# A change to a kernel

A Trainium2 kernel in raw Bass. Each change is traced through the code before it is run; then its result is given, and at the end why.

## The inputs

From the reference program:

~~~python
kernel_name = 'mk_perceiver_d1_seqx_r8_4dff60'
~~~

The reference program's inputs, by name, type and shape:

~~~text
x: float32 [64, 64, 128]
ctx_1024: float32 [64, 128, 128]
L0_xattn_Wq: float32 [128, 128]
L0_xattn_bq: float32 [128]
L0_xattn_Wk: float32 [128, 128]
L0_xattn_bk: float32 [128]
L0_xattn_Wv: float32 [128, 128]
L0_xattn_bv: float32 [128]
L0_xattn_Wo: float32 [128, 128]
L0_xattn_bo: float32 [128]
L0_xattn_gamma: float32 [128]
L0_xattn_beta: float32 [128]
L0_attn_Wq: float32 [128, 128]
L0_attn_bq: float32 [128]
L0_attn_Wk: float32 [128, 128]
L0_attn_bk: float32 [128]
L0_attn_Wv: float32 [128, 128]
L0_attn_bv: float32 [128]
L0_attn_Wo: float32 [128, 128]
L0_attn_bo: float32 [128]
L0_ffn_shared_w1: float32 [512, 128]
L0_ffn_shared_w2: float32 [128, 512]
L0_ffn_experts_w1: float32 [8, 512, 128]
L0_ffn_experts_w2: float32 [8, 128, 512]
L0_ffn_gate_w: float32 [8, 128]
~~~

## The kernel

This version passes the check below. Parts that the changes do not touch are left out, as marked.

~~~python
import numpy as np
import concourse.bass as bass
from concourse import mybir
from contextlib import ExitStack
F32 = mybir.dt.float32
F16 = mybir.dt.float16
BF16 = mybir.dt.bfloat16
U32 = mybir.dt.uint32
I32 = mybir.dt.int32
ALU = mybir.AluOpType
ACT = mybir.ActivationFunctionType
AX = mybir.AxisListType
B, S, SK, D = 64, 64, 128, 128
HEADS = 16
HD = D // HEADS
P = 128
EPS = 1e-5
E, HID = 8, 512
# ... lines 19 to 25 stand in the diff
CB = 4
GROUPS = 4
JH = 4
UNITS = PAIRS * GROUPS
VW = 2 * HD + 1
NE = E + 1
CH = HID // P
# ... lines 33 to 40 stand in the diff
BU = CH // 2
T = B * S
REGION = T + BR
ROW = D + 2
BLOCKS = -(-((2 * T + E * (BR - 1)) // BR) // 8) * 8
LB = 8
N0 = BEFORE * CH
N1 = N0 + BLOCKS * BU
NU = N1 + (FG - BEFORE) * CH
NOWHERE = 1 << 20
ROWS = ["xbq", "xbk", "xbv", "xbo", "abq", "abk", "abv", "abo", "gamma", "beta"]
MATS = ["xWq", "xWk", "xWv", "xWo", "aWq", "aWk", "aWv", "aWo"]
# ... lines 53 to 61 left out
GATE_STEPS = 9
# ... lines 63 to 69 left out
WSCALE = 256.0
# ... lines 71 to 75 left out
def need(eng, sem, value):
    if not isinstance(value, int) or value > 0:
        eng.wait_ge(sem, value)
def perceiver(nc, x, ctx, mats, rows, sw1, sw2, ew1, ew2, gate_w, out):
    es = ExitStack()
    with es:
        def sb(name, shape, dt=F32):
            return es.enter_context(nc.sbuf_tensor(name, shape, dt))
        def sem(name):
            return es.enter_context(nc.semaphore(name))
        attention = ExitStack()
        def asb(name, shape, dt=F32):
            return attention.enter_context(nc.sbuf_tensor(name, shape, dt))
        x_all = sb("x_all", [P, NT, D])
        x2T_hi = sb("x2T_hi", [P, NT * P], F16)
        x2T_lo = sb("x2T_lo", [P, NT * P], F16)
# ... lines 92 to 98 stand in the diff
        minus_half = sb("minus_half", [P, 2])
# ... lines 100 to 106 stand in the diff
        gateT = vec[:, len(ROWS):len(ROWS) + E]
        gate_hi = sb("gate_hi", [P, E], F16)
        gate_lo = sb("gate_lo", [P, E], F16)
        iota8 = sb("iota8", [P, E])
        before = sb("before", [P, P], F16)
        ones16 = sb("ones16", [P, P], F16)
        region = sb("region", [P, E])
        block_no = sb("block_no", [1, BLOCKS + 1])
        block_no_i = sb("block_no_i", [1, BLOCKS + 1], I32)
        fills = sb("fills", [1, T // BR])
        fills_i = sb("fills_i", [1, T // BR], I32)
# ... lines 118 to 123 stand in the diff
        W2_hi = sb("W2_hi", [P, NE * HID], F16)
        W2_lo = sb("W2_lo", [P, NE * HID], F16)
        lg = sb("lg", [P, NT, E])
        top = sb("top", [P, NT, 8])
        idx = sb("idx", [P, NT, 8], U32)
        idxf = sb("idxf", [P, NT, 2])
        g12 = sb("g12", [P, NT, 2])
        gtmp = sb("gtmp", [P, NT])
        chosen = [sb(f"chosen{n}", [P, NT, E], F16) for n in range(2)]
        either = sb("either", [P, NT, E], F16)
        row_at = sb("row_at", [P, NT, E])
        row_pick = sb("row_pick", [P, NT, E])
        row_f = sb("row_f", [P, NT, 2])
        row_no = sb("row_no", [P, 2, NT], U32)
        per_tile = sb("per_tile", [P, 2, E], F16)
        load = sb("load", [1, E])
        fill = sb("fill", [1, E, T // BR])
# ... lines 141 to 156 left out
        mat_in = asb("mat_in", [P, len(MATS), D])
        WT = asb("WT", [P, len(MATS), D])
# ... lines 159 to 169 left out
        V_hi = [asb(f"V_hi{r}", [P, CB * HEADS // 2, VW], F16) for r in range(2)]
        V_lo = [asb(f"V_lo{r}", [P, CB * HEADS // 2, VW], F16) for r in range(2)]
# ... lines 172 to 198 left out
        h32 = [sb(f"h32_{r}", [P, U_N]) for r in range(RING)]
        h_hi = [sb(f"h_hi{r}", [P, U_N], F16) for r in range(RING)]
        h_lo = [sb(f"h_lo{r}", [P, U_N], F16) for r in range(RING)]
        xrow = [sb(f"xrow{r}", [P, BT, ROW]) for r in range(LB)]
# ... lines 203 to 209 stand in the diff
        T_ps = bank[0:2]
        M_ps = bank[2:4]
        PV_ps = bank[4:6]
        X_ps = bank[6:8]
        XB = {n: X_ps[b] for n, _, _, b in MISC}
        W_ps = bank[2:6]
        G_ps = X_ps[0]
# ... lines 217 to 223 stand in the diff
        setup_pe, setup_ev, setup_dve = sem("setup_pe"), sem("setup_ev"), sem("setup_dve")
        mm = {n: sem(f"mm_{n}") for n in SLOT_OF}
        ev = {n: sem(f"ev_{n}") for n in SLOT_OF}
        m_done, max_done = sem("m_done"), sem("max_done")
        t_done, exp_done = sem("t_done"), sem("exp_done")
        v_done, norm_done, norm_step = sem("v_done"), sem("norm_done"), sem("norm_step")
        p_hi_done, p_lo_dve, p_lo_pool = sem("p_hi_done"), sem("p_lo_dve"), sem("p_lo_pool")
        q_ready, k_hi_ready, v_hi_ready = sem("q_ready"), sem("k_hi_ready"), sem("v_hi_ready")
        qm_hi_ready, qlo_full, qm_lo_ready = sem("qm_hi_ready"), sem("qlo_full"), sem("qm_lo_ready")
        LN = ["x", "y", "x1", "x2"]
        stat = {n: sem(f"stat_{n}") for n in LN}
        vpe_done = {n: sem(f"vpe_{n}") for n in LN}
        rstd_done = {n: sem(f"rstd_{n}") for n in LN}
        normed = {n: sem(f"normed_{n}") for n in LN}
        xb_done, yg_done, x1_done, x1b_done = sem("xb_done"), sem("yg_done"), sem("x1_done"), sem("x1b_done")
        x2_done = ev["z"]
        sm_max, nbias_done, p2_done, rrs_done = sem("sm_max"), sem("nbias_done"), sem("p2_done"), sem("rrs_done")
        x2T_hi_done = sem("x2T_hi_done")
        wt_pe, wt_hi, wt_lo = sem("wt_pe"), sem("wt_hi"), sem("wt_lo")
        lg_ev, gate_step, gate_exp = sem("lg_ev"), sem("gate_step"), sem("gate_exp")
        u_done, silu_done, hhi_done, hlo_done = sem("u_done"), sem("silu_done"), sem("hhi_done"), sem("hlo_done")
        d_done, y_done = sem("d_done"), sem("y_done")
        picked, placed, padded = sem("picked"), sem("placed"), sem("padded")
        table, tables_ready = sem("table"), sem("tables_ready")
        row_step, rows_full, block_seen = sem("row_step"), sem("rows_full"), sem("block_seen")
        listed_done = sem("listed_done")
# ... lines 250 to 256 stand in the diff
        x_v = x.rearrange("(t two) s d -> (two s) t d", two=2)
        out_v = out.rearrange("(t two) s d -> (two s) t d", two=2)
        ctx_v = ctx.rearrange("b k d -> k b d")
        def two_tiles(h):
            return slice(2 * h, 2 * h + 2) if isinstance(h, int) else bass.ds(h * 2, 2)
        def one_tile(h, t):
# ... lines 263 to 270 stand in the diff
                step(i * 2 + 1, 1)
            for h in range(HALVES - 2, HALVES + 2):
                step(h, h % 2)
        def beside(h, s):
            return s if isinstance(h, int) and h == PART_STEP else None
        def weights_at(h, s):
            n = h * UNITS + s - WEIGHTS_FROM if isinstance(h, int) else -1
# ... lines 278 to 288 left out
        def low_part(eng, h, s):
            eng.wait_ge(p_hi_done, UNITS * h + s + 1)
            need(eng, v_done, UNITS * h + s - 3)
            eng.tensor_tensor(p_lo[:, s % 4, :], p32[:, s % 2, :], p_hi[:, s % 4, :],
                              ALU.subtract).then_inc(low_of(h, s)[0], 1)
        def bank_free(eng, name, h):
            at = [n for n, *_ in MISC].index(name)
            own = MISC[at][3]
            for back in list(range(at - 1, -1, -1)) + list(range(len(MISC) - 1, at, -1)):
                n, _, rel, b = MISC[back]
                hh = h + rel - (1 if back > at else 0)
                if b == own and runs(n, hh):
                    eng.wait_ge(ev[n], 1 if n in ONCE else (hh + 1) * (2 if n == "z" else 1))
                    return
        def one(n):
# ... lines 304 to 321 stand in the diff
                load(i * 2 + 1, 1)
            for n in range(2 * NE):
                e = n // 2
                w = ((ew1, ew2)[n % 2][e] if e < E else (sw1, sw2)[n % 2])
                need(sp, wt_pe, n - 3)
                sp.dma_start(w_in[:, n % 4, :, :],
                             w.rearrange("(c p) d -> p c d", p=P) if n % 2 == 0 else w.rearrange("d (c h) -> d c h", h=P)
                             ).then_inc(w_loaded[n % 4], 16)
            sp.wait_ge(consts_pool, CONSTS)
            sp.dma_start(listed[E * REGION:E * REGION + BR, :].rearrange("(a p) d -> p a d", p=P),
                         padding[:, :, :]).then_inc(padded, 16)
            sp.wait_ge(tables_ready, 3)
            for e in range(E):
                first = sp.value_load(pad0[0:1, e:e + 1], min_val=0, max_val=E * REGION - BR)
                sp.dma_start(listed[bass.ds(first, BR), :].rearrange("(a p) d -> p a d", p=P),
                             padding[:, :, :]).then_inc(padded, 16)
            sp.wait_ge(padded, 16 * (E + 1))
            sp.wait_ge(listed_done, 16 * 2 * NT)
            def fetch(i):
                for b in range(LB):
                    need(sp, scattered[b % RING], i * (32 * LB // RING) + 32 * (b // RING - 1))
                    first = sp.value_load(row0[0:1, one(i * LB + b)], min_val=0, max_val=E * REGION)
                    sp.dma_start(xrow[b][:, :, :], listed[bass.ds(first, BR), :].rearrange("(a p) d -> p a d", p=P)
                                 ).then_inc(loaded[b], 16)
            fetch(0)
            with sp.Fori(1, BLOCKS // LB) as i:
                fetch(i)
            for r in range(RING):
# ... lines 350 to 359 stand in the diff
                if g >= BEFORE:
                    sp.wait_ge(y_done, BEFORE + BLOCKS + g - BEFORE + 1)
                sp.dma_start(out_v[:, tiles, :], x_all[:, tiles, :]).then_inc(stored, 16)
            sp.wait_ge(stored, 16 * FG)
        @block.gpsimd
        def _(pool):
            pool.dma_start(gate_in[:, :], gate_w).then_inc(gate_loaded, 16)
            pool.memset(ident[:, :], 0.0).then_inc(consts_pool, 1)
            pool.memset(head_sel[:, :, :], 1.0).then_inc(consts_pool, 1)
            pool.memset(causal[:, :], 0.0).then_inc(consts_pool, 1)
            pool.wait_ge(consts_pool, 3)
            pool.affine_select(out=ident[:, :], in_=ident[:, :], compare_op=ALU.not_equal, fill=1.0, base=0,
                               pattern=[[-1, P]], channel_multiplier=1).then_inc(consts_pool, 1)
            pool.affine_select(out=head_sel[:, :, :], in_=head_sel[:, :, :], compare_op=ALU.is_ge, fill=0.0, base=0,
                               pattern=[[-JH * HD, GROUPS], [-HD, JH]], channel_multiplier=1).then_inc(consts_pool, 1)
            pool.affine_select(out=causal[:, :], in_=causal[:, :], compare_op=ALU.is_ge, fill=MASKED, base=0,
                               pattern=[[-1, P]], channel_multiplier=1).then_inc(consts_pool, 1)
            pool.wait_ge(consts_pool, 6)
            pool.affine_select(out=head_sel[:, :, :], in_=head_sel[:, :, :], compare_op=ALU.is_ge, fill=0.0,
                               base=HD - 1, pattern=[[JH * HD, GROUPS], [HD, JH]],
                               channel_multiplier=-1).then_inc(consts_pool, 1)
            pool.wait_ge(consts_pool, 7)
# ... lines 382 to 412 stand in the diff
                need(pool, normed[n], h * 2)
                pool.tensor_tensor(vpe[:, i, :], mv[:, i, :, 1], eps2[:, :], ALU.add).then_inc(vpe_done[n], 1)
                pool.wait_ge(vpe_done[n], h + 1)
                pool.tensor_tensor(rstd[:, i, :], vpe[:, i, :], minus_half[:, :], ALU.pow).then_inc(rstd_done[n], 1)
            def send(part, m):
# ... lines 418 to 423 left out
                pool.indirect_dma_start(out=listed[:, :], out_offset=bass.IndirectOffsetOnAxis(ap=row_no[:, n, t:t + 1], axis=0),
                                        in_=rows_of[:, t, n, :], in_offset=None).then_inc(listed_done, 16)
            sent = [0]
            def step(h, r):
                for s in range(UNITS):
# ... lines 429 to 436 left out
                    if s == 3 and valid(h + 1):
# ... lines 438 to 440 left out
                        pool.tensor_tensor(q_lo[:, :], q32[:, :], q_hi[:, :], ALU.subtract).then_inc(qlo_full, 1)
                        pool.wait_ge(qlo_full, h + 2)
                        need(pool, t_done, UNITS * h)
                        pool.tensor_tensor(qm_lo[1 - r][:, :, :, :],
                                           q_lo[:, :].rearrange("p (b q) -> p b q", q=S).unsqueeze(2).broadcast_to([P, CB, JH, S]),
                                           head_mask[:, :].unsqueeze(1).unsqueeze(3).broadcast_to([P, CB, JH, S]),
                                           ALU.mult).then_inc(qm_lo_ready, 1)
                    if s == 4 and valid(h - 1):
                        root("y", h - 1)
                        pool.wait_ge(normed["y"], (h - 1) * 2 + 2)
                        pool.tensor_tensor(yg[:, :, :], yn[:, :, :],
                                           bcast[:, 2:3, :].broadcast_to([P, 2, D]), ALU.mult).then_inc(yg_done, 1)
# ... lines 453 to 456 left out
                        pool.tensor_tensor(x1[1 - r][:, :, :], yg[:, :, :], xb[:, :, :], ALU.add).then_inc(x1_done, 1)
                    if s == 5 and valid(h - 1):
                        root("x1", h - 1)
                        pool.wait_ge(x1_done, h)
                        pool.tensor_tensor(x1b[1 - r][:, :, :], x1[1 - r][:, :, :],
                                           bcast[:, 1:2, :].broadcast_to([P, 2, D]), ALU.add).then_inc(x1b_done, 1)
                    if s == 0 and valid(h - 3):
                        root("x2", h - 3)
                    if s == 7 and valid(h):
                        pool.wait_ge(x_in, (h + 1) * 16)
# ... lines 467 to 474 stand in the diff
            for m in range(2 * (PARTS[1][1] - PARTS[1][0])):
                send(1, m)
            def scatter(i):
                for b in range(LB):
                    pool.wait_ge(y_done, i * LB + BEFORE + b + 1)
                    need(pool, block_seen, i * LB + b)
                    pool.tensor_tensor(wait_mark[:, :], eps2[:, 0:1], eps2[:, 0:1], ALU.add).then_inc(block_seen, 1)
                    for t in range(BT):
                        pool.indirect_dma_start(out=results[:, :],
                                                out_offset=bass.IndirectOffsetOnAxis(ap=xrow[b][:, t, D:D + 1].bitcast(U32), axis=0),
                                                in_=y_sb[b % RING][:, t, :], in_offset=None,
                                                bounds_check=2 * T - 1, oob_is_err=False).then_inc(scattered[b % RING], 16)
            scatter(0)
# ... lines 488 to 510 stand in the diff
            def weights_hi(n):
                act.wait_ge(wt_pe, n + 1)
                dst = (W1_hi, W2_hi)[n % 2]
                act.activation(dst[:, n // 2 * HID:n // 2 * HID + HID], W_ps[n % 4][:, :], ACT.Copy, scale=WSCALE).then_inc(wt_hi, 1)
            def second_weight(part):
                tiles = slice(*PARTS[part])
                act.wait_ge(gate_step, GATE_STEPS * part + 1)
                act.activation(gtmp[:, tiles], g12[:, tiles, 0], ACT.Exp).then_inc(gate_exp, 1)
            def evacuate(name, h, dst, src, func=ACT.Copy, **kw):
                act.wait_ge(mm[name], h + 1)
                act.activation(dst, src, func, **kw).then_inc(ev[name], 1)
            def step(h, r):
                a, b, c, d = h + 1, h - 1, h - 2, h - 3
                for s in range(UNITS):
# ... lines 525 to 587 left out
                    if s == 6 and valid(d):
                        act.wait_ge(mm["x2T"], d + 1)
                        act.activation(x2T_hi[:, half_cols(d)], XB["x2T"][:, 0:2 * P], ACT.Copy).then_inc(x2T_hi_done, 1)
# ... lines 591 to 597 left out
            def unit(n, k):
                act.wait_ge(u_done, n + 1)
                need(act, hlo_done, n - RING + 1)
                act.activation(h32[k % RING][:, :], U_ps[k % RING][:, :], ACT.Silu, scale=1.0 / WSCALE).then_inc(silu_done, 1)
                act.wait_ge(silu_done, n + 1)
                need(act, d_done, n - RING + 1)
                act.activation(h_hi[k % RING][:, :], h32[k % RING][:, :], ACT.Copy).then_inc(hhi_done, 1)
            def block_in(j, b):
                act.wait_ge(xT_pe, j + 1)
                if not isinstance(j, int) or j > 1:
                    act.wait_ge(u_done, j * BU + (N0 - 2 * BU + BU))
                act.activation(xT_hi[b % 2][:, :], X_ps[b % 2][:, 0:BR], ACT.Copy).then_inc(xT_hi_done, 1)
            def routed(i, end):
                for b in range(LB):
                    for q in range(BU):
# ... lines 613 to 619 stand in the diff
            second_weight(1)
            for n in range(EARLY * CH, N0):
                if n == N0 - BU:
                    block_in(0, 0)
                unit(n, n)
            routed(0, False)
            with act.Fori(1, BLOCKS // LB - 1) as i:
                routed(i, False)
            routed(BLOCKS // LB - 1, True)
            for n in range(N1, NU):
# ... lines 630 to 647 stand in the diff
                dve.memset(scratch[:, 2 * i:2 * i + 1], 0.0)
                for t in range(2):
                    dve.bn_stats(st[:, i, t, :], src[:, t, :]).then_inc(stat[n], 1)
                dve.wait_ge(stat[n], h * 4 + 2)
# ... lines 652 to 654 left out
            def normalise(n, h, src, dst):
                i = LN.index(n)
                dve.wait_ge(rstd_done[n], h + 1)
                dve.wait_ge(stat[n], h * 4 + 4)
                for t in range(2):
                    dve.tensor_scalar(dst[:, t, :], src[:, t, :], mv[:, i, t, 0:1], rstd[:, i, t:t + 1],
                                      ALU.subtract, ALU.mult).then_inc(normed[n], 1)
            def weights_lo(n):
                dve.wait_ge(wt_hi, n + 1)
                part = slice(n // 2 * HID, n // 2 * HID + HID)
                dve.scalar_tensor_tensor((W1_lo, W2_lo)[n % 2][:, part], W_ps[n % 4][:, :], WSCALE, (W1_hi, W2_hi)[n % 2][:, part],
                                         ALU.mult, ALU.subtract).then_inc(wt_lo, 1)
            def route(part, stage):
# ... lines 668 to 670 left out
                base = GATE_STEPS * part
# ... lines 672 to 734 left out
            def step(h, r):
# ... lines 736 to 828 left out
            def unit(n, k):
                dve.wait_ge(hhi_done, n + 1)
                need(dve, d_done, n - RING + 1)
                dve.tensor_tensor(h_lo[k % RING][:, :], h32[k % RING][:, :], h_hi[k % RING][:, :],
                                  ALU.subtract).then_inc(hlo_done, 1)
            def block_in(j, b):
                dve.wait_ge(xT_hi_done, j + 1)
                dve.tensor_tensor(xT_lo[b % 2][:, :], X_ps[b % 2][:, 0:BR], xT_hi[b % 2][:, :],
                                  ALU.subtract).then_inc(xT_lo_done, 1)
            def block_out(i, b):
                dve.wait_ge(d_done, i * (LB * BU) + N0 + b * BU + BU)
                need(dve, scattered[b % RING], i * (32 * LB // RING) + 32 * (b // RING))
                for t in range(BT):
                    last = dve.tensor_scalar(y_sb[b % RING][:, t, :], Y_ps[b % 2][:, t * D:t * D + D],
                                             xrow[b][:, t, D + 1:D + 2], None, ALU.mult)
                last.then_inc(y_done, 1)
            def shared_out(g):
                dve.wait_ge(d_done, (g + 1) * CH if g < BEFORE else N1 + (g - BEFORE + 1) * CH)
                tiles = x_all[:, g * GT:g * GT + GT, :]
# ... lines 848 to 858 stand in the diff
                tiles = x_all[:, g * GT:g * GT + GT, :]
                dve.tensor_tensor(tiles, tiles, buf[:, 0, :, :], ALU.add).then_inc(routed_added, 1)
            def routed(i, first, end):
                for b in range(LB):
                    for q in range(BU):
# ... lines 864 to 870 stand in the diff
                                block_out(i if b else i - 1, (b - 1) % LB)
            def shared_before(first, end):
                for n in range(first, end):
# ... lines 874 to 882 stand in the diff
                route(1, stage)
            dve.wait_ge(table, 1)
            dve.tensor_tensor(fill[:, :, :], load[:, :].unsqueeze(2).broadcast_to([1, E, T // BR]),
                              fills[:, :].unsqueeze(1).broadcast_to([1, E, T // BR]), ALU.is_gt).then_inc(table, 1)
            dve.tensor_tensor(pad0[:, :], load[:, :], region[0:1, :], ALU.add).then_inc(tables_ready, 1)
            dve.wait_ge(table, 2)
            dve.tensor_reduce(nblocks[:, :], fill[:, :, :], AX.X, ALU.add).then_inc(table, 1)
            dve.wait_ge(table, 3)
            dve.tensor_tensor(t88[:, :, :], nblocks[:, :].unsqueeze(1).broadcast_to([1, E, E]), upto[:, :, :],
                              ALU.mult).then_inc(table, 1)
            dve.wait_ge(table, 4)
            dve.tensor_reduce(last_block[:, :], t88[:, :, :], AX.X, ALU.add).then_inc(table, 1)
            dve.wait_ge(table, 5)
            dve.tensor_tensor(passed[:, :, :], block_no[:, :].unsqueeze(2).broadcast_to([1, BLOCKS + 1, E]),
                              last_block[:, :].unsqueeze(1).broadcast_to([1, BLOCKS + 1, E]), ALU.is_ge).then_inc(table, 1)
            dve.wait_ge(table, 6)
            dve.tensor_reduce(b_exp[:, :], passed[:, :, :], AX.X, ALU.add).then_inc(table, 1)
            dve.tensor_tensor(t408[:, :, :], passed[:, :, :], nblocks[:, :].unsqueeze(1).broadcast_to([1, BLOCKS + 1, E]),
                              ALU.mult).then_inc(table, 1)
            dve.wait_ge(table, 8)
            dve.tensor_reduce(b_first[:, :], t408[:, :, :], AX.X, ALU.add).then_inc(table, 1)
            dve.tensor_scalar(w_col[:, :], b_exp[:, :], float(HID), None, ALU.mult).then_inc(tables_ready, 1)
            dve.wait_ge(table, 9)
            dve.tensor_tensor(b_row[:, :], block_no[:, :], b_first[:, :], ALU.subtract).then_inc(table, 1)
            dve.wait_ge(table, 10)
            dve.tensor_scalar(b_first[:, :], b_exp[:, :], float(REGION), None, ALU.mult).then_inc(table, 1)
            dve.wait_ge(table, 11)
            dve.scalar_tensor_tensor(b_row[:, :], b_row[:, :], float(BR), b_first[:, :], ALU.mult, ALU.add).then_inc(table, 1)
            dve.wait_ge(table, 12)
            dve.tensor_scalar(row0[:, :], b_row[:, :], float(E * REGION), None, ALU.min).then_inc(tables_ready, 1)
            shared_before(EARLY * CH, N0)
            routed(0, True, False)
# ... lines 915 to 927 stand in the diff
            shared_out(FG - 1)
# ... lines 929 to 956 stand in the diff
                x = XB[name]
                if name == "xnT":
                    pe.wait_ge(normed["x"], 2 * h + 2)
                    for t in range(2):
                        last = pe.transpose(x[:, t * P:t * P + P], xn[:, t, :], ident[:, :])
                if name == "ctxT":
                    pe.wait_ge(ctx_loaded, 16 * h + 16)
                    for b in range(CB):
                        last = pe.transpose(x[:, b * P:b * P + P], ctx_in[:, parity["a"], b, :], ident[:, :])
# ... lines 966 to 1049 left out
            def step(h, r):
# ... lines 1051 to 1138 left out
            def shared_up(n):
                g, c = (n // CH) if n < N0 else BEFORE + (n - N1) // CH, n % CH
                tokens = slice(g * GT * P, (g + 1) * GT * P)
                up(n, n, lambda _: slice(E * HID + c * P, E * HID + c * P + P), (x2T_hi[:, tokens], x2T_lo[:, tokens]), U_N)
# ... lines 1143 to 1147 left out
            def block_rows(j, b, i):
                need(pe, xT_lo_done, j - 1)
                pe.wait_ge(loaded[b % LB], (i + b // LB) * 16 + 16)
                for t in range(BT):
                    last = pe.transpose(X_ps[b % 2][:, t * P:t * P + P], xrow[b % LB][:, t, 0:D], ident[:, :])
                last.then_inc(xT_pe, 1)
            def weights_of(j):
                return pe.value_load(w_col[0:1, one(j)], min_val=0, max_val=E * HID)
            def routed_up(i, b, q, col):
                j = i * LB + b
                if q == 0:
                    pe.wait_ge(xT_hi_done, j + 1)
                    pe.wait_ge(xT_lo_done, j + 1)
                up(i * (LB * BU) + N0 + b * BU + q, b * BU + q, lambda c: bass.ds(col + (q * BU + c) * P, P),
                   (xT_hi[b % 2][:, :], xT_lo[b % 2][:, :]), BR)
            def routed_down(i, b, q, col):
                if q == 0:
                    pe.wait_ge(y_done, i * LB + BEFORE + b - 1)
# ... lines 1166 to 1204 stand in the diff
            for name in ("x2T", "x1T", "z"):
                pe.wait_ge(ev[name], HALVES)
# ... lines 1207 to 1219 stand in the diff
          "aWq": "L0_attn_Wq", "aWk": "L0_attn_Wk", "aWv": "L0_attn_Wv", "aWo": "L0_attn_Wo",
          "xbq": "L0_xattn_bq", "xbk": "L0_xattn_bk", "xbv": "L0_xattn_bv", "xbo": "L0_xattn_bo",
          "abq": "L0_attn_bq", "abk": "L0_attn_bk", "abv": "L0_attn_bv", "abo": "L0_attn_bo",
          "gamma": "L0_xattn_gamma", "beta": "L0_xattn_beta"}
# ... lines 1224 to 1238 left out
~~~

## The check

Each version is built for the chip and then run in the instruction-level simulator with its race detector on. The run must end, and the outputs must be finite and agree with the reference within bounds. A version can fail by a data race, a semaphore race, a deadlock, NaN or inf, wrong values, a read of memory that it has not written, or a refusal by the build. The simulator fills memory that was never written with NaN and refuses most reads of bytes that still belong to an earlier tile.

## Change 1, to the kernel above

~~~diff
--- before.py
+++ after.py
@@ -19,7 +19,7 @@
 XSCALE = float(HD) ** -0.5
 ASCALE = float(D) ** -0.5
 MASKED = -1e30
-CONSTS = 57
+CONSTS = 56
 NT = B * S // P
 HALVES = 16
 PAIRS = 2
@@ -33,8 +33,9 @@
 RING = 4
 GT = 4
 FG = NT // GT
+AHEAD = 3
 EARLY = 3
-BEFORE = 4
+BEFORE = 6
 BT = 2
 BR = BT * P
 U_N = GT * P
@@ -92,7 +93,6 @@
         rows_of = sb("rows_of", [P, NT, 2, ROW])
         ident = sb("ident", [P, P])
         neg_ident = sb("neg_ident", [P, P], BF16)
-        ones_row = sb("ones_row", [1, P])
         head_sel = sb("head_sel", [P, GROUPS, JH])
         head_mask = sb("head_mask", [P, JH])
         causal = sb("causal", [P, P])
@@ -100,7 +100,6 @@
         eps2 = sb("eps2", [P, 2])
         scratch = sb("scratch", [P, 8])
         row_in = sb("row_in", [len(ROWS), D])
-        row1 = sb("row1", [1, 4, D])
         vec = sb("vec", [P, len(ROWS) + E])
         bcast = sb("bcast", [P, 4, D])
         gate_in = sb("gate_in", [E, D])
@@ -118,6 +117,7 @@
         upto = sb("upto", [1, E, E])
         padding = sb("padding", [P, BT, ROW])
         wait_mark = sb("wait_mark", [P, 1])
+        table_mark = sb("table_mark", [P, 1])
         w_in = sb("w_in", [P, 4, CH, P])
         W1_hi = sb("W1_hi", [P, NE * HID], F16)
         W1_lo = sb("W1_lo", [P, NE * HID], F16)
@@ -203,7 +203,7 @@
         xT_hi = [sb(f"xT_hi{r}", [P, BR], F16) for r in range(2)]
         xT_lo = [sb(f"xT_lo{r}", [P, BR], F16) for r in range(2)]
         y_sb = [sb(f"y_sb{r}", [P, BT, D]) for r in range(RING)]
-        yt = [sb(f"yt{r}", [P, 2, GT, D]) for r in range(2)]
+        yt = [sb(f"yt{g}", [P, 2, GT, D]) for g in range(FG)]
         listed = nc.dram_tensor("listed", (E * REGION + BR, ROW), F32).ap()
         results = nc.dram_tensor("results", (2 * T, D), F32).ap()
         bank = [es.enter_context(nc.psum_tensor(f"bank{n}", [P, 512], F32)) for n in range(8)]
@@ -217,7 +217,8 @@
         U_ps = bank[0:4]
         Y_ps = bank[4:6]
         R_ps = X_ps[0]
-        mats_in, rows_in, x_in, ctx_loaded = sem("mats_in"), sem("rows_in"), sem("x_in"), sem("ctx_loaded")
+        x_mats_in, a_mats_in = sem("x_mats_in"), sem("a_mats_in")
+        rows_in, x_in, ctx_loaded = sem("rows_in"), sem("x_in"), sem("ctx_loaded")
         w_loaded = [sem(f"w_loaded{r}") for r in range(4)]
         gate_loaded, gate_split = sem("gate_loaded"), sem("gate_split")
         consts, consts_pool = sem("consts"), sem("consts_pool")
@@ -250,7 +251,7 @@
         loaded = [sem(f"loaded{r}") for r in range(LB)]
         xT_pe, xT_hi_done, xT_lo_done = sem("xT_pe"), sem("xT_hi_done"), sem("xT_lo_done")
         scattered = [sem(f"scattered{r}") for r in range(RING)]
-        yt_loaded = [sem(f"yt_loaded{r}") for r in range(2)]
+        yt_loaded = [sem(f"yt_loaded{g}") for g in range(FG)]
         yt_summed, odd_summed, routed_added = sem("yt_summed"), sem("odd_summed"), sem("routed_added")
         stored = sem("stored")
         block = es.enter_context(nc.Block())
@@ -263,8 +264,10 @@
             return slice(2 * h + t, 2 * h + t + 1) if isinstance(h, int) else bass.ds(h * 2 + t, 1)
         def half_cols(h):
             return slice(2 * P * h, 2 * P * (h + 1)) if isinstance(h, int) else bass.ds(h * (2 * P), 2 * P)
-        def most_steps(eng, step):
+        def most_steps(eng, step, setup):
             for h in range(-2, 4):
+                if h == 0:
+                    setup()
                 step(h, h % 2)
             with eng.Fori(2, (HALVES - 2) // 2) as i:
                 step(i * 2, 0)
@@ -304,18 +307,27 @@
             return slice(n, n + 1) if isinstance(n, int) else bass.ds(n, 1)
         @block.sync
         def _(sp):
-            for n, m in enumerate(mats):
-                sp.dma_start(mat_in[:, n, :], m).then_inc(mats_in, 16)
-            def load(h, r):
+            def load_mats(first, sem_):
+                for n in range(first, first + 4):
+                    sp.dma_start(mat_in[:, n, :], mats[n]).then_inc(sem_, 16)
+            def load_x(h):
                 tiles = two_tiles(h)
-                batches = slice(CB * h, CB * h + CB) if isinstance(h, int) else bass.ds(h * CB, CB)
                 need(sp, x_in, 16 * h)
                 sp.dma_start(x_all[:, tiles, :], x_v[:, tiles, :]).then_inc(x_in, 16)
+            def load_ctx(h, r):
+                batches = slice(CB * h, CB * h + CB) if isinstance(h, int) else bass.ds(h * CB, CB)
                 need(sp, mm["ctxT"], h - 1)
                 need(sp, ctx_loaded, 16 * h)
                 sp.dma_start(ctx_in[:, r, :, :],
                              ctx_v[:, batches, :]).then_inc(ctx_loaded, 16)
-            load(0, 0)
+            def load(h, r):
+                load_x(h)
+                load_ctx(h, r)
+            load_x(0)
+            load_mats(0, x_mats_in)
+            load_ctx(0, 0)
+            sp.wait_ge(rows_in, 16 * len(ROWS))
+            load_mats(4, a_mats_in)
             load(1, 1)
             with sp.Fori(1, HALVES // 2) as i:
                 load(i * 2, 0)
@@ -350,10 +362,8 @@
                 sp.wait_ge(scattered[r], 32 * (BLOCKS // RING))
             res = results.rearrange("(n t p) d -> p n t d", p=P, n=2)
             for g in range(FG):
-                if g >= 2:
-                    sp.wait_ge(routed_added, g - 1)
                 for n in range(2):
-                    sp.dma_start(yt[g % 2][:, n, :, :], res[:, n, g * GT:g * GT + GT, :]).then_inc(yt_loaded[g % 2], 16)
+                    sp.dma_start(yt[g][:, n, :, :], res[:, n, g * GT:g * GT + GT, :]).then_inc(yt_loaded[g], 16)
             for g in range(FG):
                 tiles = slice(g * GT, g * GT + GT)
                 sp.wait_ge(routed_added, g + 1)
@@ -382,31 +392,7 @@
             pool.memset(causal[S:P, 0:S], MASKED).then_inc(consts_pool, 1)
             pool.wait_ge(consts_pool, 8)
             pool.memset(minus_half[:, :], -0.5).then_inc(consts_pool, 1)
-            pool.memset(ones_row[:, :], 1.0).then_inc(consts_pool, 1)
             pool.memset(eps2[:, :], EPS).then_inc(consts_pool, 1)
-            for r in range(2):
-                pool.memset(V_hi[r][:, :, 2 * HD:VW], 1.0).then_inc(consts_pool, 1)
-                pool.memset(V_lo[r][:, :, 2 * HD:VW], 0.0).then_inc(consts_pool, 1)
-            for e in range(E):
-                pool.memset(iota8[:, e:e + 1], float(e)).then_inc(consts_pool, 1)
-                pool.memset(region[:, e:e + 1], float(e * REGION)).then_inc(consts_pool, 1)
-                pool.memset(upto[:, e, 0:e + 1], 1.0).then_inc(consts_pool, 1)
-                if e < E - 1:
-                    pool.memset(upto[:, e, e + 1:E], 0.0).then_inc(consts_pool, 1)
-            pool.memset(ones16[:, :], 1.0).then_inc(consts_pool, 1)
-            pool.memset(padding[:, :, :], 0.0).then_inc(consts_pool, 1)
-            pool.memset(before[:, :], 1.0).then_inc(consts_pool, 1)
-            pool.iota(block_no_i[:, :], pattern=[[1, BLOCKS + 1]], base=0, channel_multiplier=0).then_inc(consts_pool, 1)
-            pool.iota(fills_i[:, :], pattern=[[BR, T // BR]], base=0, channel_multiplier=0).then_inc(consts_pool, 1)
-            for n in range(2):
-                pool.iota(rows_of[:, :, n, D:D + 1].bitcast(I32), pattern=[[P, NT], [0, 1]], base=n * T,
-                          channel_multiplier=1).then_inc(consts_pool, 1)
-            pool.wait_ge(consts_pool, CONSTS - 4)
-            pool.affine_select(out=before[:, :], in_=before[:, :], compare_op=ALU.is_gt, fill=0.0, base=0,
-                               pattern=[[1, P]], channel_multiplier=-1).then_inc(consts_pool, 1)
-            pool.memset(padding[:, :, D:D + 1].bitcast(I32), NOWHERE).then_inc(consts_pool, 1)
-            pool.tensor_copy(block_no[:, :], block_no_i[:, :]).then_inc(consts_pool, 1)
-            pool.tensor_copy(fills[:, :], fills_i[:, :]).then_inc(consts_pool, 1)
             def root(n, h):
                 i = LN.index(n)
                 pool.wait_ge(stat[n], h * 4 + 4)
@@ -467,8 +453,34 @@
                         need(pool, x1_done, h)
                         pool.tensor_tensor(xb[:, :, :], x_all[:, two_tiles(h), :],
                                            bcast[:, 3:4, :].broadcast_to([P, 2, D]), ALU.add).then_inc(xb_done, 1)
-            pool.wait_ge(setup_dve, 3)
-            most_steps(pool, step)
+            def setup():
+                for r in range(2):
+                    pool.memset(V_hi[r][:, :, 2 * HD:VW], 1.0).then_inc(consts_pool, 1)
+                    pool.memset(V_lo[r][:, :, 2 * HD:VW], 0.0).then_inc(consts_pool, 1)
+                for e in range(E):
+                    pool.memset(iota8[:, e:e + 1], float(e)).then_inc(consts_pool, 1)
+                    pool.memset(region[:, e:e + 1], float(e * REGION)).then_inc(consts_pool, 1)
+                    pool.memset(upto[:, e, 0:e + 1], 1.0).then_inc(consts_pool, 1)
+                    if e < E - 1:
+                        pool.memset(upto[:, e, e + 1:E], 0.0).then_inc(consts_pool, 1)
+                pool.memset(ones16[:, :], 1.0).then_inc(consts_pool, 1)
+                pool.memset(padding[:, :, :], 0.0).then_inc(consts_pool, 1)
+                pool.memset(before[:, :], 1.0).then_inc(consts_pool, 1)
+                pool.iota(block_no_i[:, :], pattern=[[1, BLOCKS + 1]], base=0, channel_multiplier=0).then_inc(consts_pool, 1)
+                pool.iota(fills_i[:, :], pattern=[[BR, T // BR]], base=0, channel_multiplier=0).then_inc(consts_pool, 1)
+                for n in range(2):
+                    pool.iota(rows_of[:, :, n, D:D + 1].bitcast(I32), pattern=[[P, NT], [0, 1]], base=n * T,
+                              channel_multiplier=1).then_inc(consts_pool, 1)
+                pool.wait_ge(consts_pool, CONSTS - 4)
+                pool.affine_select(out=before[:, :], in_=before[:, :], compare_op=ALU.is_gt, fill=0.0, base=0,
+                                   pattern=[[1, P]], channel_multiplier=-1).then_inc(consts_pool, 1)
+                pool.memset(padding[:, :, D:D + 1].bitcast(I32), NOWHERE).then_inc(consts_pool, 1)
+                pool.tensor_copy(block_no[:, :], block_no_i[:, :]).then_inc(consts_pool, 1)
+                pool.tensor_copy(fills[:, :], fills_i[:, :]).then_inc(consts_pool, 1)
+                pool.wait_ge(setup_dve, 3)
+            pool.wait_ge(setup_dve, 1)
+            pool.wait_ge(consts_pool, 10)
+            most_steps(pool, step, setup)
             step(HALVES + 2, 0)
             for m in range(sent[0], 2 * (PARTS[0][1] - PARTS[0][0])):
                 send(0, m)
@@ -488,23 +500,25 @@
             with pool.Fori(1, BLOCKS // LB) as i:
                 scatter(i)
             for g in range(0, FG, 2):
-                pool.wait_ge(yt_loaded[0], 32 * (g // 2 + 1))
-                pool.tensor_tensor(yt[0][:, 0, :, :], yt[0][:, 0, :, :], yt[0][:, 1, :, :],
+                pool.wait_ge(yt_loaded[g], 32)
+                pool.tensor_tensor(yt[g][:, 0, :, :], yt[g][:, 0, :, :], yt[g][:, 1, :, :],
                                    ALU.add).then_inc(yt_summed, 1)
         @block.scalar
         def _(act):
             for n, v in enumerate(rows):
                 act.dma_start(row_in[n:n + 1, :], v.rearrange("(a n) -> a n", a=1)).then_inc(rows_in, 16)
-            for n, name in enumerate(("xbo", "abo", "gamma", "beta")):
-                act.dma_start(row1[:, n, :], rows[ROWS.index(name)].rearrange("(a n) -> a n", a=1)).then_inc(rows_in, 16)
-            for n in range(2):
-                act.wait_ge(setup_pe, n + 1)
-                act.activation(WT[:, 4 * n:4 * n + 4, :], X_ps[n][:, :], ACT.Copy).then_inc(setup_ev, 1)
-            act.wait_ge(setup_pe, 3)
-            act.activation(vec[:, :], X_ps[0][:, 0:len(ROWS) + E], ACT.Copy).then_inc(setup_ev, 1)
-            act.wait_ge(setup_pe, 4)
-            act.activation(bcast[:, :, :], X_ps[1][:, :], ACT.Copy).then_inc(setup_ev, 1)
-            act.wait_ge(setup_ev, 3)
+            act.wait_ge(consts_pool, 10)
+            act.activation(table_mark[:, :], eps2[:, 0:1], ACT.Exp)
+            act.wait_ge(setup_pe, 1)
+            act.activation(WT[:, 0:4, :], T_ps[0][:, :], ACT.Copy).then_inc(setup_ev, 1)
+            act.wait_ge(setup_pe, 2)
+            act.activation(vec[:, :], T_ps[1][:, 0:len(ROWS) + E], ACT.Copy).then_inc(setup_ev, 1)
+            act.wait_ge(setup_ev, 2)
+            def setup():
+                act.wait_ge(setup_pe, 3)
+                act.activation(WT[:, 4:8, :], T_ps[0][:, :], ACT.Copy).then_inc(setup_ev, 1)
+                act.wait_ge(setup_pe, 4)
+                act.activation(bcast[:, :, :], T_ps[1][:, :], ACT.Copy).then_inc(setup_ev, 1)
             def col(name):
                 n = ROWS.index(name)
                 return vec[:, n:n + 1]
@@ -613,7 +627,7 @@
                         if q == 0 and not (end and b == LB - 1):
                             block_in(i * LB + b + 1, b + 1)
                         unit(i * (LB * BU) + N0 + b * BU + q, b * BU + q)
-            most_steps(act, step)
+            most_steps(act, step, setup)
             for n in range(EARLY * CH):
                 unit(n, n)
             step(HALVES + 2, 0)
@@ -630,18 +644,20 @@
                 unit(n, n)
         @block.vector
         def _(dve):
-            dve.wait_ge(consts_pool, CONSTS)
+            dve.wait_ge(consts_pool, 7)
             dve.tensor_reduce(head_mask[:, :], head_sel[:, :, :].rearrange("p a j -> p j a"), AX.X,
                               ALU.add).then_inc(setup_dve, 1)
             dve.tensor_scalar(neg_ident[:, :], ident[:, :], -1.0, None, ALU.mult).then_inc(setup_dve, 1)
-            dve.wait_ge(setup_ev, 3)
-            dve.tensor_scalar(gate_hi[:, :], gateT, WSCALE, None, ALU.mult).then_inc(gate_split, 1)
-            dve.wait_ge(gate_split, 1)
-            dve.scalar_tensor_tensor(gate_lo[:, :], gateT, WSCALE, gate_hi[:, :], ALU.mult, ALU.subtract).then_inc(gate_split, 1)
-            dve.wait_ge(setup_ev, 4)
-            dve.wait_ge(setup_pe, 5)
-            dve.tensor_tensor(bcast[:, 0:2, :], bcast[:, 0:2, :],
-                              X_ps[0][:, 0:2 * D].rearrange("p (n d) -> p n d", d=D), ALU.add).then_inc(setup_dve, 1)
+            def setup():
+                dve.wait_ge(consts_pool, CONSTS)
+                dve.wait_ge(setup_ev, 2)
+                dve.tensor_scalar(gate_hi[:, :], gateT, WSCALE, None, ALU.mult).then_inc(gate_split, 1)
+                dve.wait_ge(gate_split, 1)
+                dve.scalar_tensor_tensor(gate_lo[:, :], gateT, WSCALE, gate_hi[:, :], ALU.mult, ALU.subtract).then_inc(gate_split, 1)
+                dve.wait_ge(setup_ev, 4)
+                dve.wait_ge(setup_pe, 5)
+                dve.tensor_tensor(bcast[:, 0:2, :], bcast[:, 0:2, :],
+                                  PV_ps[0][:, 0:2 * D].rearrange("p (n d) -> p n d", d=D), ALU.add).then_inc(setup_dve, 1)
             def statistics(n, h, src):
                 i = LN.index(n)
                 need(dve, normed[n], h * 2)
@@ -848,11 +864,11 @@
                 dve.scalar_tensor_tensor(tiles, Y_ps[g % 2][:, :].rearrange("p (t d) -> p t d", d=D), 1.0 / WSCALE, tiles,
                                          ALU.mult, ALU.add).then_inc(y_done, 1)
             def routed_in(g):
-                buf = yt[g % 2]
+                buf = yt[g]
                 if g % 2 == 0:
                     dve.wait_ge(yt_summed, g // 2 + 1)
                 else:
-                    dve.wait_ge(yt_loaded[1], 32 * (g // 2 + 1))
+                    dve.wait_ge(yt_loaded[g], 32)
                     dve.tensor_tensor(buf[:, 0, :, :], buf[:, 0, :, :], buf[:, 1, :, :], ALU.add).then_inc(odd_summed, 1)
                     dve.wait_ge(odd_summed, g // 2 + 1)
                 dve.wait_ge(y_done, g + 1 + (BLOCKS if g >= BEFORE else 0))
@@ -864,7 +880,7 @@
                         if q == 0 and not (end and b == LB - 1):
                             block_in(i * LB + b + 1, b + 1)
                         unit(i * (LB * BU) + N0 + b * BU + q, b * BU + q)
-                        if q == 0:
+                        if q == BU - 1:
                             if first and b == 0:
                                 shared_out(BEFORE - 1)
                             else:
@@ -874,9 +890,9 @@
                     if n == N0 - BU:
                         block_in(0, 0)
                     unit(n, n)
-                    if n % CH == 0 and n > 0:
+                    if n % CH == 1 and n > 1:
                         shared_out(n // CH - 1)
-            most_steps(dve, step)
+            most_steps(dve, step, setup)
             shared_before(0, EARLY * CH)
             step(HALVES + 2, 0)
             for stage in range(6):
@@ -915,13 +931,12 @@
             with dve.Fori(1, BLOCKS // LB - 1) as i:
                 routed(i, False, False)
             routed(BLOCKS // LB - 1, False, True)
-            adds = {N1 + CH + 1: (0,), N1 + CH + 2: (1,), N1 + CH + 3: (2,), N1 + 2 * CH: (3,), N1 + 2 * CH + 1: (4,),
-                    N1 + 2 * CH + 2: (5,), N1 + 3 * CH + 1: (6,)}
+            adds = {N1 + CH + 1: (0,), N1 + CH + 2: (1, 2), N1 + CH + 3: (3, 4, 5, 6)}
             for n in range(N1, NU):
                 unit(n, n)
-                if n == N1:
+                if n == N1 + 1:
                     block_out(BLOCKS // LB - 1, LB - 1)
-                elif (n - N1) % CH == 0:
+                elif (n - N1) % CH == 1:
                     shared_out(BEFORE + (n - N1) // CH - 1)
                 for g in adds.get(n, ()):
                     routed_in(g)
@@ -929,28 +944,37 @@
             routed_in(FG - 1)
         @block.tensor
         def _(pe):
-            pe.wait_ge(consts_pool, CONSTS)
-            pe.wait_ge(mats_in, 16 * len(MATS))
-            for n in range(2):
+            pe.wait_ge(consts_pool, 4)
+            pe.wait_ge(x_mats_in, 16 * 4)
+            for m in range(4):
+                last = pe.transpose(T_ps[0][:, m * P:m * P + P], mat_in[:, m, :], ident[:, :])
+            last.then_inc(setup_pe, 1)
+            pe.wait_ge(rows_in, 16 * len(ROWS))
+            pe.wait_ge(gate_loaded, 16)
+            nv = len(ROWS)
+            pe.transpose(T_ps[1][:, 0:nv], row_in[:, :], ident[0:nv, 0:nv])
+            pe.transpose(T_ps[1][:, nv:nv + E], gate_in[:, :], ident[0:E, 0:E]).then_inc(setup_pe, 1)
+            def setup():
+                pe.wait_ge(consts_pool, CONSTS)
+                pe.wait_ge(a_mats_in, 16 * 4)
+                pe.wait_ge(setup_ev, 1)
                 for m in range(4):
-                    last = pe.transpose(X_ps[n][:, m * P:m * P + P], mat_in[:, 4 * n + m, :], ident[:, :])
+                    last = pe.transpose(T_ps[0][:, m * P:m * P + P], mat_in[:, 4 + m, :], ident[:, :])
                 last.then_inc(setup_pe, 1)
-            pe.wait_ge(rows_in, 16 * (len(ROWS) + 4))
-            pe.wait_ge(gate_loaded, 16)
-            pe.wait_ge(setup_ev, 1)
-            nv = len(ROWS)
-            pe.transpose(X_ps[0][:, 0:nv], row_in[:, :], ident[0:nv, 0:nv])
-            pe.transpose(X_ps[0][:, nv:nv + E], gate_in[:, :], ident[0:E, 0:E]).then_inc(setup_pe, 1)
-            pe.wait_ge(setup_ev, 2)
-            pe.matmul(X_ps[1][:, :], ones_row[:, :], row1[:, :, :], start=True, stop=True).then_inc(setup_pe, 1)
-            pe.wait_ge(setup_ev, 3)
-            for n, (bv, wo) in enumerate((("xbv", "xWo"), ("abv", "aWo"))):
-                c = ROWS.index(bv)
-                last = pe.matmul(X_ps[0][:, n * D:n * D + D], vec[:, c:c + 1].broadcast_to([P, P]),
-                                 WT[:, MATS.index(wo), :], start=True, stop=True)
-            last.then_inc(setup_pe, 1)
-            pe.wait_ge(setup_ev, 4)
-            pe.wait_ge(setup_dve, 3)
+                pe.wait_ge(setup_ev, 2)
+                for n, name in enumerate(("xbo", "abo", "gamma", "beta")):
+                    r = ROWS.index(name)
+                    last = pe.matmul(T_ps[1][:, n * D:n * D + D], ident[0:nv, r:r + 1].broadcast_to([nv, P]), row_in[:, :],
+                                     start=True, stop=True)
+                last.then_inc(setup_pe, 1)
+                pe.wait_ge(setup_ev, 3)
+                for n, (bv, wo) in enumerate((("xbv", "xWo"), ("abv", "aWo"))):
+                    c = ROWS.index(bv)
+                    last = pe.matmul(PV_ps[0][:, n * D:n * D + D], vec[:, c:c + 1].broadcast_to([P, P]),
+                                     WT[:, MATS.index(wo), :], start=True, stop=True)
+                last.then_inc(setup_pe, 1)
+                pe.wait_ge(setup_ev, 4)
+                pe.wait_ge(setup_dve, 3)
             def W(name):
                 return WT[:, MATS.index(name), :]
             def shared_bank(name, h):
@@ -1166,39 +1190,39 @@
                 down(i * (LB * BU) + N0 + b * BU + q, b * BU + q, lambda c: bass.ds(col + (q * BU + c) * P, P),
                      Y_ps[b % 2], BR, q == 0, q == BU - 1)
             def routed(i, end):
-                col = weights_of(i * LB)
-                for b in range(LB):
-                    final = end and b == LB - 1
-                    ahead = None if final else weights_of(i * LB + b + 1)
-                    for q in range(BU):
-                        if q == 0 and not (end and b >= LB - 2):
-                            block_rows(i * LB + b + 2, b + 2, i)
-                        if final:
-                            shared_up(N1 + q)
-                        else:
-                            routed_up(i, b + 1, q, ahead)
-                        routed_down(i, b, q, col)
-                    col = ahead
+                for m in range(LB * BU):
+                    b, q = (m + AHEAD) // BU, (m + AHEAD) % BU
+                    if q == 0 and not (end and b >= LB):
+                        col[i * LB + b] = weights_of(i * LB + b)
+                    if q == 0 and not (end and b + 1 >= LB):
+                        block_rows(i * LB + b + 1, b + 1, i)
+                    if end and b >= LB:
+                        shared_up(N1 + m + AHEAD - LB * BU)
+                    else:
+                        routed_up(i, b, q, col[i * LB + b])
+                    routed_down(i, m // BU, m % BU, col[i * LB + m // BU])
             def shared_before(first, end):
                 for n in range(first, end):
-                    if n == N0 - 2 * BU:
+                    m = n + AHEAD - N0
+                    if m == -BU:
                         pe.wait_ge(table, 1)
                         pe.wait_ge(ev["rank"], 2)
-                        block_rows(0, 0, 0)
-                    if n == N0 - BU:
-                        block_rows(1, 1, 0)
-                    if n < N0 - BU:
-                        shared_up(n + BU)
+                    if m >= -BU and m % BU == 0:
+                        block_rows(m // BU + 1, m // BU + 1, 0)
+                    if m < 0:
+                        shared_up(n + AHEAD)
                     else:
-                        if n == N0 - BU:
+                        if m == 0:
                             pe.wait_ge(tables_ready, 2)
-                            ahead = weights_of(0)
-                        routed_up(0, 0, n - (N0 - BU), ahead)
+                        if m % BU == 0:
+                            col[m // BU] = weights_of(m // BU)
+                        routed_up(0, m // BU, m % BU, col[m // BU])
                     shared_down(n)
-            most_steps(pe, step)
+            col = {}
+            most_steps(pe, step, setup)
             pe.wait_ge(exp_done, UNITS * HALVES)
             pe.wait_ge(wt_lo, 2 * NE)
-            for n in range(BU):
+            for n in range(AHEAD):
                 shared_up(n)
             shared_before(0, EARLY * CH)
             step(HALVES + 2, 0)
@@ -1207,13 +1231,11 @@
             logits(1)
             ranks(1)
             shared_before(EARLY * CH, N0)
-            routed(0, False)
-            with pe.Fori(1, BLOCKS // LB - 1) as i:
-                routed(i, False)
-            routed(BLOCKS // LB - 1, True)
+            for i in range(BLOCKS // LB):
+                routed(i, i == BLOCKS // LB - 1)
             for n in range(N1, NU):
-                if n + BU < NU:
-                    shared_up(n + BU)
+                if n + AHEAD < NU:
+                    shared_up(n + AHEAD)
                 shared_down(n)
     return nc
 _NAMES = {"xWq": "L0_xattn_Wq", "xWk": "L0_xattn_Wk", "xWv": "L0_xattn_Wv", "xWo": "L0_xattn_Wo",
~~~

### Trace

1. Hunks in order.
- CONSTS 57 to 56; AHEAD=3 new; BEFORE 4 to 6.
- `ones_row` and `row1` dropped; `table_mark` added; `yt` and `yt_loaded` grow from 2 to FG.
- `mats_in` splits into `x_mats_in` and `a_mats_in`; `most_steps` calls `setup()` at h == 0.
- Sync: load order changes; the wait on `routed_added` before `yt` loads goes.
- Pool: 46 constant writes move into `setup`; the entry waits become `setup_dve` 1 and `consts_pool` 10.
- Scalar: a dummy Exp; setup evacuations move from `X_ps` to `T_ps`, half of them into `setup`.
- Vector: gate split and bcast add move to `setup`, reading `PV_ps[0]`; block and shared outputs move one unit later; `adds` is rewritten.
- Tensor: setup uses banks 0, 1 and 4; up-projections run AHEAD units ahead; the routed loop is unrolled, with `col` a dict.

2. Constant count. Before `setup`: 3 memsets, 3 selects, 1 select, 1 causal memset, `minus_half`, `eps2`, giving 10. In `setup`: 4 for V, 31 for the E loop (45), 3 memsets (48), 2 iotas (50), 2 iotas (52). `CONSTS - 4` is 52, and the last four reach 56. The count closes.

3. Early constant waits. PE waits for 4. Pool waits for 3 first, then issues the `ident` select ahead of the others. All increments come from Pool; each Q7 core runs FIFO and completion joins all eight, so the fourth is `ident`. DVE's 7 follows `pool.wait_ge(consts_pool, 6)`, so `head_sel` and `ident` are complete. Scalar's 10 covers `eps2`. `table_mark` is never read, so its missing increment harms nothing.

4. Is `head_mask` ordered for every reader in steps -2 and -1, now that PE waits for `setup_dve` 3 only at h == 0? DVE writes it as `setup_dve` 1. Pool waits for that before any `root`, so `rstd_done["x"]` follows it; DVE's `normalise` waits on `rstd_done`, PE's xnT waits on `normed["x"]`, and Scalar's xnT evacuation waits on PE. The chain covers users of q.

5. Setup counters. `setup_pe`: 1 = x mats, 2 = vec, 3 = a mats, 4 = bcast, 5 = bias. `setup_ev`: 1 = WT[0:4], 2 = vec, 3 = WT[4:8], 4 = bcast. PE rewrites `T_ps[0]` after `setup_ev` 1 and `T_ps[1]` after 2. The bias matmuls wait for 3, covering vec and both WT halves. DVE reads bank 4 after `setup_pe` 5 and bcast after `setup_ev` 4. PE enters step 0 only after `setup_ev` 4 and `setup_dve` 3. No bank is rewritten before its reader within these lines.

6. Do steps -2 and -1 use banks 0, 1 or 4, or read WT before `setup_ev` 1? The PE step lines are left out. The printed XB tiles live in `X_ps`, which setup no longer touches. Scalar waits for `setup_ev` 2 before its first `evacuate`, so a projection fed by a Scalar evacuation follows WT[0:4]. Nothing printed contradicts this.

7. Is there a cycle at h == 0? Pool writes constants with no wait outside itself until `setup_dve` 3. PE's setup needs CONSTS, `a_mats_in` and Scalar's `setup_ev` 3 and 4, which need only `setup_pe` 3 and 4. DVE then finishes and releases Pool and PE. Sync loads the a mats after `rows_in` 160, filled by Scalar's first ten DMAs, before any wait on `mm["ctxT"]`. No printed wait closes a cycle. bcast is first read by Pool at `s == 7 and valid(h)`, thus h = 0, after `setup_dve` 3.

8. The bcast matmul: lhsT is `ident[0:10, r:r+1]` broadcast to [10, 128], rhs is row_in [10, 128]; the result is row r on all partitions. Four groups in one bank run to completion in turn, each at its own columns, so the clearing of `has_written` (PSUM page of the Trainium skill) loses no partial sum.

9. V columns. Pool writes column `2*HD` during step 0, while V evacuations may write the other columns; the bytes are disjoint if those evacuations stay within 0:2*HD, lines left out. PE reads V after CONSTS.

10. Sizes: CH=4, BU=2, FG=8, BLOCKS=40, N0=24, N1=104, NU=112. PE prologue issues ups 0, 1, 2. At n=19, m=-2: `block_rows(0)` and up 22. At n=21, m=0: `block_rows(1)`, `col[0]`, up 24. At n=23, m=2: `block_rows(2)`, `col[1]`, up 26. `routed` i=0, m=0: b=1, q=1, up 27, down 24. The sequence has no gap.

11. Middle and end. i=0, m=15 gives b=9, q=0: `col[9]`, `block_rows(10, 10, 0)`, `loaded[2]` at 32, correct for the second fetch. At i=1, m=0, `col[9]` exists. i=4, m=11: b=7, and `block_rows` is skipped. m=13..15 issue `shared_up` 104..106; the tail begins with 107. All indices stay in range.

12. Can up 24+2b, issued before down 21+2b, deadlock on `xT_lo_done` b+1? DVE reaches `block_in(b)` after unit 21+2b and `block_out(b-3)`, which needs `d_done` 20+2b, or down 19+2b, already issued. Unit 21+2b needs an earlier up and down 17+2b. For b=0, `shared_out(4)` needs down 19; for b=2, `shared_out(5)` needs down 23, issued before up 28. With q == 0 as before instead of `q == BU - 1`, the order would be tighter; here it closes.

13. xT buffers. Scalar's `block_in(j)` waits for `u_done` 2j+22, which is every up through block j-2. `block_rows(j)` waits for `xT_lo_done` j-1, freeing the `X_ps` bank. U has four banks and three ups of lead; up n+3 reuses the bank of unit n-1, whose down precedes it. `up` itself is left out, but the lead fits the ring.

14. `y_done` order: shared 0, 1 at n=5, 9; 2, 3, 4 at 13, 17, 21; 5 in `routed(0)`; 40 blocks; then 6 at n=109 and 7 last. `block_out(39)` at 105 needs `d_done` 104, satisfied. `routed_down` block 0 waits for 5, so `shared_out(4)` has freed `Y_ps[0]`; block 1 waits for 6. Even BEFORE keeps the bank parity.

15. `adds`: 0 at 109, 1 and 2 at 110, 3..6 at 111, 7 last. `routed_in(6)` needs `y_done` 47, given at 109. Each `yt` now has one load pair and a fixed 32 wait, so the removed recycling wait guards nothing. Pool produces `yt_summed` 1..4 for g = 0, 2, 4, 6 and DVE waits for g//2+1.

16. Space. `yt` goes from 8 to 32 KiB, `row1` and `ones_row` return 2.5 KiB. The attention stack and its closing are partly left out, so a total cannot be formed. The forty PE `value_load` results now stay in `col`, where the earlier loop traced about 27; the Trainium skill does not say how many registers are available. Neither gives a shown refusal.

17. Weighing: no fault is certain or shown. The riskiest new access is the use of setup data in steps -2 and -1, closed by `pool.wait_ge(setup_dve, 1)` and `act.wait_ge(setup_ev, 2)`; the unrolled routed order is closed by the wait on `xT_lo_done`. Residual risk is space, registers and left-out step lines. The forecast is a pass.

Verdict before the run: it passes the check (chance of passing: 80 in 100).

### Result

The version passed the check.

## Why change 1 passed

A near version failed with a data race:

~~~text
RaceCondition: Single-core race (core 0)
READ(eps2) without proper synchronization with prior op WRITE(eps2) which is Pool instruction #16, but this READ is only synchronized with Pool instructions through #14.
Prior Instruction I-629 :  PL Memset out=[dt.float32@eps2_set:[[2, 128], [1, 2]]] mode=Const constant=925353388  update:S[consts_pool]++1
Current Instruction I-632 :  PL TensorTensor wait:S[stat_x]>=4 out=[dt.float32@vpe_set:[[8, 128], [1, 2]]] in=[dt.float32@mv_set+1:[[16, 128], [2, 2]], dt.float32@eps2_set:[[2, 128], [1, 2]]] op=AluOpType.add  update:S[vpe_x]++1
~~~

From that version to this one:

~~~diff
--- before.py
+++ after.py
@@ -480,4 +480,5 @@
                 pool.wait_ge(setup_dve, 3)
             pool.wait_ge(setup_dve, 1)
+            pool.wait_ge(consts_pool, 10)
             most_steps(pool, step, setup)
             step(HALVES + 2, 0)
~~~

The change is most exposed where Pool enters the steps before the constants are all written. `minus_half` and `eps2` are Pool memsets, increments 9 and 10 of `consts_pool`, and `root` reads both on Pool. Before the change, Pool's own `pool.wait_ge(consts_pool, CONSTS - 4)` covered them, and so did `pool.wait_ge(setup_dve, 3)`, because DVE first waited for `CONSTS`. Now DVE waits only for 7, so `pool.wait_ge(setup_dve, 1)` proves nothing about 9 and 10. `pool.wait_ge(consts_pool, 10)` does: exactly ten increments precede `setup`.

The near version lacks that one line. Its message pairs the `eps2` memset (I-629, Pool instruction #16) with the `vpe` add in `root` (I-632), which is ordered only through #14. That fits `pool.wait_ge(consts_pool, 8)`, which stands just before the `minus_half` and `eps2` memsets.

The deciding rule comes from the message: Pool program order alone does not order a Pool read after a Pool write. The GPSIMD page warns of this where another core wrote the partitions. Here both operands start at partition 0, so each core reads its own partitions; harm on a chip is not run. The other reorderings (setup banks, three units of lead, eight `yt` buffers) lack no needed wait in the printed lines; the dropped `sp.wait_ge(routed_added, g - 1)` guarded a reuse of `yt` that no longer happens.

The trace in hindsight. The forecast was right, but no step tested Pool's own reads of `eps2` and `minus_half`; step 1 lists the wait for 10 and step 3 checks only Scalar's. Step 17 is false: early use of setup data "closed by `pool.wait_ge(setup_dve, 1)` and `act.wait_ge(setup_ev, 2)`". The near version has both lines and fails; `pool.wait_ge(consts_pool, 10)` closes it.

The counts recompute: 10 early and 46 moved constants, N0 24, N1 104, NU 112, `y_done` 47, 27 and 40 loads. Steps 6 and 9 rested on left-out step lines, step 13 on the unprinted `up`, and step 16 left space and registers open. The pass settles these for the build and the simulator only.

To carry over. When a late all-constants wait is replaced by smaller early ones, list each constant that the early steps read and check that the new threshold counts its write, including Pool reads of Pool's own memsets.
